# A change to a kernel

A Trainium2 kernel in raw Bass. Each change is traced through the code before it is run; then its result is given, and at the end why.

## The inputs

From the reference program:

~~~python
kernel_name = 'mk_perceiver_d2_seqx_r8_99e5c0'
~~~

The reference program's inputs, by name, type and shape:

~~~text
x: float32 [16, 64, 128]
ctx_1024: float32 [16, 1601, 128]
mask_Bx1x1xS2_ff0: float32 [16, 1, 1, 1601]
L0_xattn_Wq: float32 [128, 128]
L0_xattn_bq: float32 [128]
L0_xattn_Wk: float32 [128, 128]
L0_xattn_bk: float32 [128]
L0_xattn_Wv: float32 [128, 128]
L0_xattn_bv: float32 [128]
L0_attn_W_Q: float32 [128, 128]
L0_attn_W_K: float32 [128, 128]
L0_attn_W_V: float32 [128, 128]
L0_attn_W_o: float32 [128, 128]
L0_ffn_gate: float32 [128, 8]
L0_ffn_experts_w1: float32 [8, 128, 512]
L0_ffn_experts_w2: float32 [8, 512, 128]
L0_ffn_experts_w3: float32 [8, 128, 512]
L1_xattn_cq_w: float32 [128, 128]
L1_xattn_cq_b: float32 [128]
L1_xattn_ck_w: float32 [128, 128]
L1_xattn_ck_b: float32 [128]
L1_xattn_cv_w: float32 [128, 128]
L1_xattn_cv_b: float32 [128]
L1_xattn_co_w: float32 [128, 128]
L1_xattn_co_b: float32 [128]
L1_xattn_co_g: float32 [128]
L1_xattn_co_be: float32 [128]
L1_xattn_sq_w: float32 [128, 128]
L1_xattn_sq_b: float32 [128]
L1_xattn_sk_w: float32 [128, 128]
L1_xattn_sk_b: float32 [128]
L1_xattn_sv_w: float32 [128, 128]
L1_xattn_sv_b: float32 [128]
L1_xattn_so_w: float32 [128, 128]
L1_xattn_so_b: float32 [128]
L1_xattn_so_g: float32 [128]
L1_xattn_so_be: float32 [128]
L1_xattn_fi_w: float32 [128, 512]
L1_xattn_fi_b: float32 [512]
L1_xattn_fo_w: float32 [512, 128]
L1_xattn_fo_b: float32 [128]
L1_xattn_fo_g: float32 [128]
L1_xattn_fo_be: float32 [128]
L1_attn_key: float32 [256, 2, 128]
L1_attn_value: float32 [256, 2, 128]
L1_attn_in_w: float32 [384, 128]
L1_attn_in_b: float32 [384]
L1_attn_out_w: float32 [128, 128]
L1_attn_out_b: float32 [128]
L1_ffn_W_router: float32 [128, 8]
L1_ffn_b_router: float32 [8]
L1_ffn_W1: float32 [8, 128, 512]
L1_ffn_b1: float32 [8, 512]
L1_ffn_W2: float32 [8, 512, 128]
L1_ffn_b2: float32 [8, 128]
~~~

## The kernel

This version passes the check below. Parts that the changes do not touch are left out, as marked.

~~~python
from contextlib import ExitStack
import concourse.bass as bass
from concourse import mybir
F32 = mybir.dt.float32
F32R = mybir.dt.float32r
U32 = mybir.dt.uint32
ALU = mybir.AluOpType
ACT = mybir.ActivationFunctionType
AX = mybir.AxisListType.X
ABSMAX = bass.bass_isa.ReduceOp.max
BATCH, SEQ, DIM = 16, 64, 128
TOKENS = BATCH * SEQ
PAIRS = TOKENS // 128
HEADS, HD = 16, 8
KEYS = 1601
FULL = KEYS // 128
TAIL = KEYS - FULL * 128
KT = FULL + 1
KPAD = KEYS + 1
CHUNKS = [(0, 512), (512, 512), (1024, 512), (1536, KPAD - 1536)]
ROUNDS = PAIRS // 2
EXPERTS, FF = 8, 512
FC = FF // 128
EPS = 1e-5
QMAX = 127.0
ROUND = 12582912.0
NEG = -1e30
# ... lines 28 to 30 left out
    def __init__(self, sem, steps):
        self.sem, self.at, self.n = sem, {s: k + 1 for k, s in enumerate(steps)}, len(steps)
        assert len(self.at) == self.n
        self.steps, self.next = list(steps), 0
    def done(self, ins, step):
        assert self.steps[self.next] == step, (step, self.steps[self.next])
        self.next = (self.next + 1) % self.n
        ins.then_inc(self.sem, 1)
    def value(self, step, i=0):
        return i * self.n + self.at[step]
def build(nc, A, out, scratch, mask_parts):
    ctx = ExitStack()
    with ctx:
        def sb(name, shape, dt=F32):
            return ctx.enter_context(nc.sbuf_tensor(name, shape, dt))
        def sem(name):
            return ctx.enter_context(nc.semaphore(name))
        PS = ctx.enter_context(nc.psum_tensor("PS", [128, 8 * 512], F32))
        def bank(k, n=512, parts=128):
            return PS[0:parts, 512 * k:512 * k + n]
        consts = sb("consts", [128, C_END])
# ... lines 52 to 57 left out
        W = {}
# ... lines 59 to 69 left out
        COLS = {}
# ... lines 71 to 74 left out
        ROWS = {}
# ... lines 76 to 93 left out
        ctxT = sb("ctxT", [128, 2, KPAD])
# ... lines 95 to 105 left out
        KS = [sb("KS0", [128, 4, KPAD], F32R)[:, :, :],
              sb("KS1", [128, 4, KPAD], F32R)[:, :, :]]
        qh, ql = kh[:, 0:TOKENS], kl[:, 0:TOKENS]
        QS = sb("QS", [128, 4, TOKENS], F32R)
        QB = [sb(f"QB{b}", [128, 1024], F32R) for b in range(2)]
        VA = [value_area.rearrange("p (k h c) -> p k h c", k=KT, h=HEADS // 2),
              early[:, :].rearrange("p (k h c) -> p k h c", k=KT, h=HEADS // 2)]
        PT = sb("PT", [128, 2, 1024])
# ... lines 114 to 134 left out
        split_w = [[[QS[:, 2 * j + k, 512 * part:512 * part + 512] for part in range(2)] for k in range(2)] for j in range(2)]
        one = consts[:, C_ONE:C_ONE + 1]
        wcol = sb("wcol", [128, 2, PAIRS])
        top8 = sb("top8", [128, PAIRS, 8])
        topi = sb("topi", [128, PAIRS, 8], U32)
        gates = sb("gates", [128, 4, PAIRS, 2])
        den = sb("den", [128, PAIRS])
        hot = sb("hot", [128, PAIRS, EXPERTS])
        lg = sb("lg", [128, PAIRS, EXPERTS])
        nat_l1 = ctxT[:, :, :].rearrange("p b k -> p (b k)")
        Q_all, K_all = nat_l1[:, 0:TOKENS], nat_l1[:, TOKENS:2 * TOKENS]
        t_all = nat_l1[:, 2 * TOKENS:3 * TOKENS].rearrange("p (t d) -> p t d", t=PAIRS)
        hid = work_area[:, 0:FC * TOKENS].rearrange("p (c n) -> p c n", c=FC)
        V_all = expert_area[:, 0:2 * TOKENS]
        LANE = [dict(kbd=tail_area[:, 0:2048], pr=tail_area[:, 2048:3072], prT=prT[:, :],
                     values=tail_area[:, 3072:3360], bank=0),
                dict(kbd=PT[:, :, :].rearrange("p a n -> p (a n)"), pr=value_area[:, 0:1024],
                     prT=value_area[:, 1024:2048], values=value_area[:, 2048:2336], bank=4)]
        LANE[0].update(q=qT[:, :], smax=smax[:, :], ssum=ssum[:, :])
        LANE[1].update(q=o_sb[:, :], smax=sb("smax1", [128, HEADS])[:, :], ssum=sb("ssum1", [128, HEADS])[:, :])
        X = ctxT[:, :, :].rearrange("p b k -> p (b k)")[:, 0:3 * TOKENS].rearrange("p (s t) -> p s t", s=3)
        Y_all = PT[:, 0, :].rearrange("p (t d) -> p t d", t=PAIRS)
        WiT = early[:, 0:384].rearrange("p (c n) -> p c n", c=3)
        WoT = early[:, 384:512]
        amax = sb("amax", [128, 8])
        gmax = sb("gmax", [128, 8])
        qscale = sb("qscale", [128, 8])
        qinv = sb("qinv", [128, 8])
        unit = sb("unit", [128, 2])
        blank = sb("blank", [128, 1])
        blank_g = sb("blank_g", [128, 6])
        w_tT = prT[0:EXPERTS, :]
        P = {}
        def progress(name, steps):
            P[name] = Progress(sem(name), steps)
        def at(eng, name, step, i=0):
            eng.wait_ge(P[name].sem, P[name].value(step, i))
        loads = sem("weights_loaded")
        first_loads = sem("first_weights_loaded")
        mask_loaded = sem("mask_loaded")
# ... lines 175 to 178 left out
        def link(ins):
            ins.then_inc(dve_link, 1)
            state["links"] += 1
            nc.vector.wait_ge(dve_link, state["base"] + state["links"])
        def vdone(ins, name, step, i=0):
            P[name].done(ins, step)
            at(nc.vector, name, step, i)
        def in_loop(i, per_round, body):
            base, start = state["base"], state["links"]
            state["base"], state["links"] = base + start + i * per_round, 0
            body()
            assert state["links"] == per_round, (state["links"], per_round)
            state["base"], state["links"] = base, start
        def apart():
            nc.vector.memset(blank[:, :], 0.0)
        def apart_g(n, k):
            if not isinstance(n, int):
                nc.gpsimd.tensor_tensor(blank_g[:, k:k + 1], consts[:, 0:1], consts[:, 0:1], ALU.mult)
        V, T, S, G = nc.vector, nc.tensor, nc.scalar, nc.gpsimd
        def mm(o, l, r, start=True, stop=True, **k):
            return T.matmul(o, l, r, start=start, stop=stop, **k)
        def ln_all_vector(r, src, dst):
# ... lines 201 to 205 left out
            V.wait_ge(ln_stats, 2 * PAIRS * (r + 1))
            V.tensor_scalar(var_all[:, :].unsqueeze(2), mv_all[:, :, 1:2], EPS, None, ALU.add).then_inc(ln_var, 1)
            V.wait_ge(ln_rstd, r + 1)
            for t in range(PAIRS):
                V.tensor_scalar(dst[:, t, :], src[:, t, :], mv_all[:, t, 0:1], rstd_all[:, t:t + 1],
                                ALU.subtract, ALU.mult).then_inc(ln_xn, 1)
            V.wait_ge(ln_xn, PAIRS * (r + 1))
        def ln_all_gpsimd(r):
            G.wait_ge(ln_var, r + 1)
            G.tensor_tensor(rstd_all[:, :], var_all[:, :], minus_half.broadcast_to([128, PAIRS]), ALU.pow).then_inc(ln_rstd, 1)
        def transpose_vector(r):
            for h in range(2):
                V.wait_ge(ln_T, 2 * r + h + 1)
                V.tensor_copy(xT_all[:, 512 * h:512 * h + 512], bank(6 + h)).then_inc(ln_xT, 1)
        def transpose_tensor(r, src):
            for h in range(2):
                for t in range(4):
                    last = T.transpose(PS[:, 512 * (6 + h) + 128 * t:512 * (6 + h) + 128 * t + 128], src[:, 4 * h + t, :], ident)
                last.then_inc(ln_T, 1)
# ... lines 225 to 237 left out
        def transpose_heads():
            for h in range(2):
                for t in range(4):
                    last = T.transpose(PS[:, 512 * (6 + h) + 128 * t:512 * (6 + h) + 128 * t + 128], t_all[:, 4 * h + t, :], ident)
                last.then_inc(heads_T, 1)
        def heads_tensor(st, src, wv):
            for g in range(2 * PAIRS):
                for h in range(2):
                    last = mm(PS[64 * h:64 * h + 64, 2048 + 128 * g:2176 + 128 * g], src[:, 64 * g:64 * g + 64], wv)
            P[st + "_p"].done(last, "V")
            at(T, st + "_v", "V")
            T.wait_ge(sum_columns, 2 * int(st[1]) + 2)
            def scores(i, lane):
                L, n = LANE[lane], str(lane)
                at(T, st + "_k" + n, "kbd", i)
                at(T, st + "_g" + n, "kbd", i)
                for g in range(2):
                    for c in range(2):
                        last = mm(PS[SEQ * g:SEQ * g + SEQ, 512 * (L["bank"] + c):512 * (L["bank"] + c) + 512],
                                  L["q"][:, SEQ * g:SEQ * g + SEQ], L["kbd"][:, 1024 * g + 512 * c:1024 * g + 512 * c + 512])
                P[st + "_s" + n].done(last, "s")
            def two_tiles(i):
                for lane in range(2):
                    L, n = LANE[lane], str(lane)
                    at(T, st + "_a" + n, "exp", i)
                    for b in range(8):
                        last = T.transpose(PS[:, 512 * (L["bank"] + 2) + 128 * b:512 * (L["bank"] + 2) + 128 * b + 128],
                                           L["pr"][:, 128 * b:128 * b + 128], ident)
                    P[st + "_p" + n].done(last, "pT")
                    if not (isinstance(i, int) and i == ROUNDS - 1):
                        scores(i + 1, lane)
                    at(T, st + "_a" + n, "pT", i)
                    for g in range(2):
                        for b in range(8):
                            last = mm(PS[SEQ * g:SEQ * g + SEQ, 512 * (L["bank"] + 2) + 18 * b:512 * (L["bank"] + 2) + 18 * b + 18],
                                      L["prT"][:, 128 * b + SEQ * g:128 * b + SEQ * g + SEQ],
                                      L["values"][:, 144 * g + 18 * b:144 * g + 18 * b + 18])
                    P[st + "_o" + n].done(last, "o")
            for lane in range(2):
                scores(0, lane)
            two_tiles(0)
            with T.Fori(0, ROUNDS - 2) as i:
                two_tiles(i + 1)
            two_tiles(ROUNDS - 1)
        def heads_done(eng, st):
            if st == "a1":
                at(eng, st + "_v", "o")
            else:
                for lane in "01":
                    at(eng, st + "_v" + lane, "o", ROUNDS - 1)
        def attn_scalar(st, scale=1.0):
            with S.Fori(0, PAIRS // 2) as i:
                for lane in range(2):
                    at(S, st + f"_v{lane}", "sub", i)
                    P[st + f"_a{lane}"].done(S.activation(LANE[lane]["pr"], LANE[lane]["pr"], ACT.Exp, scale=scale), "exp")
                    P[st + f"_a{lane}"].done(
                        S.activation(LANE[lane]["values"].rearrange("p (b c) -> p b c", c=18)[:, :, 0:16],
                                     V_all[:, bass.ds(512 * i + 256 * lane, 256)].rearrange("p (b c) -> p b c", c=16),
                                     ACT.Copy), "values")
                    at(S, st + f"_p{lane}", "pT", i)
                    b = 512 * (LANE[lane]["bank"] + 2)
                    P[st + f"_a{lane}"].done(S.activation(LANE[lane]["prT"], PS[:, b:b + 1024], ACT.Copy), "pT")
        def spread_keys(eng, dst, tile, g):
            hm = head_mask.unsqueeze(2).broadcast_to([128, HEADS, SEQ])
            src = K_all[:, bass.ds(128 * tile + SEQ * g, SEQ)].unsqueeze(1).broadcast_to([128, HEADS, SEQ])
            return eng.tensor_tensor(dst[:, 1024 * g:1024 * g + 1024].rearrange("p (h k) -> p h k", h=HEADS), src, hm, ALU.mult)
        def attn_gpsimd(st):
            with G.Fori(0, PAIRS // 2) as i:
                for lane in range(2):
                    at(G, st + f"_k{lane}", "q", i)
                    apart_g(i, lane)
                    P[st + f"_g{lane}"].done(spread_keys(G, LANE[lane]["kbd"], 2 * i + lane, 1), "kbd")
        def attn_vector(st, q_bias, k_bias, v_bias, mask):
            for h in range(2):
                at(V, st + "_p", f"q{h}")
                dst = Q_all[:, 512 * h:512 * h + 512]
                if q_bias is None:
                    ins = V.tensor_scalar(dst, bank(h), HD ** -0.5, None, ALU.mult)
                else:
                    ins = V.tensor_scalar(dst, bank(h), q_bias, HD ** -0.5, ALU.add, ALU.mult)
                P[st + "_v"].done(ins, f"q{h}")
            for h in range(2):
                at(V, st + "_p", f"k{h}")
                dst = K_all[:, 512 * h:512 * h + 512]
                if k_bias is None:
                    ins = V.tensor_copy(dst, bank(2 + h))
                else:
                    ins = V.tensor_scalar(dst, bank(2 + h), k_bias, None, ALU.add)
                P[st + "_v"].done(ins, f"k{h}")
            heads_vector(st, mask)
            if v_bias is not None:
                for lane in "01":
                    at(V, st + "_v" + lane, "o", ROUNDS - 1)
                P[st + "_v"].done(V.tensor_tensor(t_all, t_all, v_bias, ALU.add), "o")
            for h in range(2):
                V.wait_ge(heads_T, 2 * int(st[1]) + h + 1)
                V.tensor_copy(K_all[:, 512 * h:512 * h + 512], bank(6 + h)).then_inc(heads_copied, 1)
            at(V, st + "_p", "y")
        def heads_vector(st, mask, unit=None):
            at(V, st + "_p", "V")
            for L in LANE:
                V.tensor_copy(L["values"].rearrange("p (b c) -> p b c", c=18)[:, :, 16:18],
                              consts[:, C_HEAD:C_HEAD + 2].unsqueeze(1).broadcast_to([128, 16, 2])).then_inc(sum_columns, 1)
            vdone(V.tensor_tensor(V_all.rearrange("p (g c) -> p g c", g=2 * PAIRS),
                                  PS[:, 2048:4096].rearrange("p (g c) -> p g c", g=2 * PAIRS),
                                  consts[:, C_VM2:C_VM2 + 128].unsqueeze(1).broadcast_to([128, 2 * PAIRS, 128]), ALU.mult),
                  st + "_v", "V")
            def keys(i, lane):
                L = LANE[lane]
                vdone(V.tensor_copy(L["q"], Q_all[:, bass.ds(256 * i + 128 * lane, 128)]), st + f"_k{lane}", "q", i)
                P[st + f"_k{lane}"].done(spread_keys(V, L["kbd"], 2 * i + lane, 0), "kbd")
            def subtract_max(i, lane):
                L = LANE[lane]
                at(V, st + f"_s{lane}", "s", i)
                sc = PS[:, 512 * L["bank"]:512 * L["bank"] + 1024].rearrange("p (h k) -> p h k", h=HEADS)
                p3 = L["pr"].rearrange("p (h k) -> p h k", h=HEADS)
                if mask is not None:
                    link(V.tensor_tensor(p3, sc, mask.unsqueeze(1).broadcast_to([128, HEADS, SEQ]), ALU.add))
                    sc = p3
                link(V.reduce_max(L["smax"], sc, AX))
                P[st + f"_v{lane}"].done(V.tensor_tensor(p3, sc, L["smax"].unsqueeze(2).broadcast_to([128, HEADS, SEQ]),
                                                         ALU.subtract), "sub")
            def normalise(i, lane):
                L = LANE[lane]
                at(V, st + f"_o{lane}", "o", i)
                blocks = PS[:, 512 * (L["bank"] + 2):512 * (L["bank"] + 2) + 144].rearrange("p (b c) -> p b c", c=18)
                s2 = L["ssum"].rearrange("p (b h) -> p b h", h=2)
                link(V.reciprocal(s2, blocks[:, :, 16:18]))
                if unit is not None:
                    link(V.tensor_scalar(L["ssum"], L["ssum"], unit, None, ALU.mult))
                P[st + f"_v{lane}"].done(
                    V.tensor_tensor(t_all[:, bass.ds(2 * i + lane, 1), :].rearrange("p t (b h d) -> p (t b) h d", b=8, h=2),
                                    blocks[:, :, 0:16].rearrange("p b (h d) -> p b h d", h=2),
                                    s2.unsqueeze(3).broadcast_to([128, 8, 2, HD]), ALU.mult), "o")
            def two_tiles(i):
                for lane in range(2):
                    subtract_max(i, lane)
                    if not (isinstance(i, int) and i == ROUNDS - 1):
                        keys(i + 1, lane)
                    if lane == 1:
                        normalise(i, 0)
                    elif not (isinstance(i, int) and i == 0):
                        normalise(i - 1, 1)
            for lane in range(2):
                keys(0, lane)
            two_tiles(0)
            with V.Fori(0, ROUNDS - 2) as i:
                in_loop(i, PER[st], lambda: two_tiles(i + 1))
            state["links"] += (ROUNDS - 2) * PER[st]
            two_tiles(ROUNDS - 1)
            normalise(ROUNDS - 1, 1)
        def route_tensor(st, r, gate, b2=None):
            for t in range(PAIRS):
                if t % 4 == 0:
                    T.wait_ge(ln_xT, 2 * r + t // 4 + 1)
                last = mm(PS[:, EXPERTS * t:EXPERTS * (t + 1)], xT_all[:, 128 * t:128 * t + 128], gate)
            P[st + "_p"].done(last, "log")
            if b2 is None:
                return
            at(T, st + "_v", "w")
            for t in range(PAIRS):
                last = T.transpose(PS[0:EXPERTS, 1024 + 128 * t:1152 + 128 * t], tok_w[:, t, :], ident)
            P[st + "_p"].done(last, "wT")
            at(T, st + "_v", "wT")
            for t in range(PAIRS):
                last = mm(PS[:, 2048 + 128 * t:2176 + 128 * t], w_tT[:, 128 * t:128 * t + 128], b2)
            P[st + "_p"].done(last, "b2")
        def route_scalar(st):
            at(S, st + "_v", "gap")
            P[st + "_a"].done(S.activation(gates[:, 2, :, :], gates[:, 1, :, :], ACT.Exp), "gate")
        def route_vector(st, bias=None):
            at(V, st + "_p", "log")
            logits = PS[:, 0:EXPERTS * PAIRS].rearrange("p (t e) -> p t e", t=PAIRS)
            if bias is None:
                link(V.tensor_copy(lg[:, :, :], logits))
            else:
                link(V.tensor_tensor(lg[:, :, :], logits, bias.unsqueeze(1).broadcast_to([128, PAIRS, EXPERTS]), ALU.add))
            found = 2 * PAIRS * int(st[1])
            for t in range(PAIRS):
# ... lines 417 to 421 left out
            link(V.tensor_copy(gates[:, 0, :, :], topi[:, :, 0:2]))
            vdone(V.tensor_tensor(gates[:, 1, :, :], top8[:, :, 0:2], top8[:, :, 0:1].broadcast_to([128, PAIRS, 2]), ALU.subtract),
                  st + "_v", "gap")
            at(V, st + "_a", "gate")
            link(V.reduce_sum(den[:, :], gates[:, 2, :, :], AX))
            link(V.reciprocal(den[:, :], den[:, :]))
            link(V.tensor_tensor(gates[:, 3, :, :], gates[:, 2, :, :], den[:, :].unsqueeze(2).broadcast_to([128, PAIRS, 2]), ALU.mult))
            every = [128, PAIRS, EXPERTS]
            for k, dst in enumerate((hot[:, :, :], tok_w[:, :, :])):
                link(V.tensor_tensor(dst, iota8.unsqueeze(1).broadcast_to(every), gates[:, 0, :, k:k + 1].broadcast_to(every), ALU.is_equal))
                link(V.tensor_tensor(dst, dst, gates[:, 3, :, k:k + 1].broadcast_to(every), ALU.mult))
            vdone(V.tensor_tensor(tok_w[:, :, :], tok_w[:, :, :], hot[:, :, :], ALU.add), st + "_v", "w")
        CH = range(FC)
        JT = [(j, t) for j in range(2) for t in range(2)]
        EXPERT_STEPS = []
# ... lines 437 to 439 left out
        def step_name(kind, n, c):
            return "%s%d%d" % (kind, *JT[n]) + ("" if c is None else str(c))
        def moe_progress(name, gated):
            progress(name + "_p", [step_name(*step) for step in EXPERT_STEPS])
            progress(name + "_a", [step_name(*step) for step in EXPERT_STEPS if step[0] == "h"])
            progress(name + "_v", ["w0", "w1"] + [step_name(*step) for step in EXPERT_STEPS if gated or step[0] == "y"])
            progress(name + "_x", ["hi", "lo"])
            progress(name + "_g", [f"{w}{part}{j}" for j in range(2) for w in (("w1", "w3") if gated else ("w1",))
                                   for part in ("hi", "lo")])
            P[name + "_w"] = [sem(name + f"_weights{j}") for j in range(2)]
        def moe_gpsimd(name, gated, i):
            for j in range(2):
                G.wait_ge(P[name + "_w"][j], 48 * i + 48)
                for k, w in enumerate((w1, w3) if gated else (w1,)):
                    hi, lo = split_w[j][k]
                    P[name + "_g"].done(G.tensor_tensor(hi, w[:, j, :], one.broadcast_to([128, FF]), ALU.mult), f"w{2 * k + 1}hi{j}")
                    at(G, name + "_g", f"w{2 * k + 1}hi{j}", i)
                    P[name + "_g"].done(G.tensor_tensor(lo, w[:, j, :], hi, ALU.subtract), f"w{2 * k + 1}lo{j}")
        def split_tokens(name, r):
            V.wait_ge(ln_xT, 2 * r + 2)
            vdone(V.tensor_copy(split_x[0], xT_all[:, :]), name + "_x", "hi")
            P[name + "_x"].done(V.tensor_tensor(split_x[1], xT_all[:, :], split_x[0], ALU.subtract), "lo")
        def moe_load(name, srcs, e, j):
            W1, W3, W2, B1 = srcs
            ld = P[name + "_w"][j]
            def dma(dst, src):
                nc.sync.dma_start(dst, src).then_inc(ld, 16)
            dma(w1[:, j, :], W1[bass.ds(e, 1), :, :].rearrange("e h f -> (e h) f"))
            dma(w2[:, j, :, :], W2[bass.ds(e, 1), :, :].rearrange("e (c p) n -> p (e c) n", p=128))
            if W3 is not None:
                dma(w3[:, j, :], W3[bass.ds(e, 1), :, :].rearrange("e h f -> (e h) f"))
            else:
                dma(b1[:, j, :], B1[bass.ds(e, 1), :].rearrange("e (c p) -> p (e c)", p=128))
        def moe_sync(sp, name, srcs):
            for j in range(2):
                moe_load(name, srcs, j, j)
            with sp.Fori(0, EXPERTS // 2 - 1) as i:
                for j in range(2):
                    at(sp, name + "_p", f"y{j}1", i)
                    moe_load(name, srcs, 2 * i + 2 + j, j)
# ... lines 480 to 509 left out
        def moe_scalar(name, gated, i):
            for kind, n, c in EXPERT_STEPS:
                if kind == "y":
                    continue
                at(S, name + "_p", step_name("h", n, c), i)
                if gated:
                    ins = S.activation(g_act[:, c % 2, :], bank(2 * (c % 2)), ACT.Silu)
                else:
                    j = JT[n][0]
                    ins = S.activation(hidT[n % 2][:, c, :], bank(2 * (c % 2)), ACT.Relu, bias=b1[:, j, c:c + 1])
                P[name + "_a"].done(ins, step_name("h", n, c))
        def moe_vector(name, gated, i):
            for j in range(2):
                vdone(V.tensor_copy(wcol[:, j, :].unsqueeze(2), tok_w[:, :, bass.ds(2 * i + j, 1)]), name + "_v", f"w{j}", i)
# ... lines 524 to 528 left out
                        P[name + "_v"].done(V.tensor_tensor(hidT[n % 2][:, c, :], g_act[:, c % 2, :],
                                                            bank(2 * (c % 2) + 1), ALU.mult), step_name("h", n, c))
# ... lines 531 to 540 left out
        QUANT = ["wi", "wo", "X", "Q", "O", "Y"]
        TG = [(0, 4), (4, 4), (8, 4), (12, 1)]
        progress("pre_p", ["WqT", "WvT"])
        progress("pre_v", ["WqT", "WvT"])
        CT = [(b, g) for b in range(2) for g in range(4)]
# ... lines 546 to 553 left out
        for st in ("a0", "a1", "a2"):
# ... lines 555 to 564 left out
        for st in ("r0", "r1"):
# ... lines 566 to 575 left out
        CS = range(len(CHUNKS))
        MAXIMA = [(p, c) for p in range(8) for c in CS]
# ... lines 578 to 599 left out
        mask_stacked = sem("mask_stacked")
        ctxT_loaded = [sem(f"ctxT_loaded{q}") for q in range(2)]
        qs_stacked = sem("qs_stacked")
        ks_stacked = [sem(f"ks_stacked{g}") for g in range(4)]
        nm_stacked = sem("nm_stacked")
        mask_split = sem("mask_split")
        mask_padded = sem("mask_padded")
        mask_saved = sem("mask_saved")
        moe_progress("e0", True)
        moe_progress("e1", False)
        progress("qw_v", ["wi", "wo", "quantised", "wiT"])
        progress("qw_p", ["wiT", "woT"])
        progress("qx_p", [f"X{s}{h}" for s in range(3) for h in range(2)])
        progress("qx_v", ["X", "Q", "O", "Y", "x"])
        progress("q_all", ["wi", "wo", "X", "Q", "O", "Y"])
        progress("qo_v", ["Xint", "Oint"])
        progress("qo_p", ["y"])
        stored = sem("stored")
        x_updated = sem("x_updated")
        consts_ready = sem("consts_ready")
        stacks_ready = sem("stacks_ready")
        ctx.enter_context(nc.allow_non_contiguous_dma(reason="bias columns"))
        block = ctx.enter_context(nc.Block())
        ctx_in = A["ctx_1024"]
        x_view = A["x"].rearrange("b s d -> (b s) d").rearrange("(t p) d -> p t d", p=128)
        out_view = out.rearrange("b s d -> (b s) d").rearrange("(t p) d -> p t d", p=128)
        WLOADS = []
        for name, t in W.items():
            src = A[name]
            if name == "L1_xattn_fo_w":
                src = src.rearrange("(c p) n -> p c n", p=128)
# ... lines 631 to 638 left out
        FIRST = [w for w in WLOADS if w[0] in (W["L0_xattn_Wq"], W["L0_xattn_Wk"], W["L0_xattn_Wv"],
                                               COLS["L0_xattn_bq"], COLS["L0_xattn_bk"], ROWS["L0_xattn_bv"])]
        WLOADS = [w for w in WLOADS if w not in FIRST]
        N_W = len(WLOADS) + 16
        def pairs(eng, pair):
            with eng.Fori(0, 3) as i:
                pair(2 * i, 0)
                pair(2 * i + 1, 1)
            pair(6, 0)
            pair(7, 1)
        def slots(eng, slot):
            for n in (-2, -1, 0, 1):
                slot(n, n % 2)
            with eng.Fori(0, 5) as i:
                slot(2 * i + 2, 0)
                slot(2 * i + 3, 1)
            for n in (12, 13, 14, 15, 16):
                slot(n, n % 2)
        BESIDE = {k: ([], None) for k in range(KT)}
# ... lines 658 to 662 left out
        def present(item, n):
            c = isinstance(n, int)
            if item == "sum":
                return not (c and n < 1)
            if item[0] == "k":
                return not (c and n > 13)
            return not (c and (n < -1 or n > 14))
        def maxima(n, k, part=None):
            m = [item for item in BESIDE[k][0] if present(item, n)]
            return m if part is None else (m[:2], m[2:])[part]
        def side(n, k):
            item = BESIDE[k][1]
            return [item] if item and present(item, n) else []
# ... lines 676 to 695 left out
        def load_pair(n, q):
            for b in range(2):
                row = ctx_in[bass.ds(2 * n + b, 1), :, :].rearrange("b k d -> (b k) d")
                nc.sync.dma_start(ctx_nat[q][:, b, 0:FULL, :], row[0:FULL * 128, :].rearrange("(p t) d -> p t d", t=FULL)
                                  ).then_inc(ctx_loaded[q], 16)
                nc.sync.dma_start(ctx_nat[q][0:TAIL, b, FULL, :], row[FULL * 128:KEYS, :]).then_inc(ctx_loaded[q], 16)
        def load_context(n, q):
            nc.sync.dma_start(ctxT[:, q, 0:KEYS], scratch[bass.ds(n, 1), :, :].rearrange("b p k -> (b p) k")
                              ).then_inc(ctxT_loaded[q], 16)
        def sync_slot(n, q):
            c = isinstance(n, int)
            if not (c and n > 14):
# ... lines 708 to 712 left out
                nc.sync.dma_start(stack[98:100, :, :].bitcast(F32),
                                  mask_parts[:, bass.ds(n + 1, 1), :].broadcast_to([2, 4, KPAD])).then_inc(mask_stacked, 16)
                for g in range(4):
                    for k, src in enumerate((kh, kh, kl)):
# ... lines 717 to 726 left out
        def _(sp):
            sp.dma_start(x[:, :, :], x_view).then_inc(x_loaded, 16)
            sp.dma_start(consts[:, :], A["consts"]).then_inc(consts_loaded, 16)
            for t, src in FIRST:
                sp.dma_start(t[:, :], src).then_inc(first_loads, 16)
# ... lines 732 to 747 left out
            def save(n):
                for b in range(2):
                    at(sp, "ct_a", f"ct{b}3", n)
                    sp.dma_start(scratch[bass.ds(2 * n + b, 1), :, :].rearrange("b p k -> (b p) k"), ctxT[:, b, 0:KEYS]
                                 ).then_inc(ctxT_saved[b], 16)
            def save_and_load(n, q):
                save(n + 1)
                at(sp, "ca_p", "pc", n)
                load_pair(n + 2, q)
# ... lines 757 to 770 left out
            sp.wait_ge(stacks_ready, 3)
            for g in range(4):
                for k, src in enumerate((qh, ql, qh)):
                    sp.dma_start(QS[32 * k:32 * k + 32, g, :].bitcast(F32), src[32 * g:32 * g + 32, :].bitcast(F32)
                                 ).then_inc(qs_stacked, 16)
            for n in (-1, 0, 1):
                sync_slot(n, n % 2)
            with sp.Fori(0, 5) as i:
                sync_slot(2 * i + 2, 0)
                sync_slot(2 * i + 3, 1)
            for n in (12, 13, 14, 15):
                sync_slot(n, n % 2)
            sp.wait_ge(P["e0_v"].sem, 4 * P["e0_v"].n)
            heads_done(sp, "a2")
            moe_sync(sp, "e1", (A["L1_ffn_W1"], None, A["L1_ffn_W2"], A["L1_ffn_b1"]))
            sp.wait_ge(P["e1_v"].sem, 4 * P["e1_v"].n)
            sp.dma_start(out_view, x[:, :, :]).then_inc(stored, 16)
            sp.wait_ge(stored, 16)
            for b in range(2):
                sp.wait_ge(ctxT_saved[b], 16 * PAIRS)
        @block.gpsimd
        def _(g):
            G.memset(co_w[:, :, :], 0.0)
            G.memset(cv_b[:, :], 0.0).then_inc(consts_ready, 1)
            g.wait_ge(consts_loaded, 16)
            ln_all_gpsimd(0)
            g.wait_ge(mask_loaded, 16)
            G.memset(mask_sb[:, KEYS:KPAD], NEG).then_inc(mask_padded, 1)
            g.wait_ge(mask_padded, 1)
            tiles = "b (t p) -> b t p"
            perm_in = mask_sb[:, 0:FULL * 128].rearrange("b (p t) -> b t p", t=FULL)
            G.tensor_copy(mask_hi[:, 0:FULL * 128].rearrange(tiles, t=FULL), perm_in).then_inc(mask_padded, 1)
            G.tensor_copy(mask_hi[:, FULL * 128:KPAD], mask_sb[:, FULL * 128:KPAD]).then_inc(mask_split, 1)
# ... lines 804 to 809 left out
            def all_max(k, step, stage):
                at(G, stage, step)
                P["q_all"].done(G.partition_all_reduce(gmax[:, k:k + 1], amax[:, k:k + 1], 128, ABSMAX),
                                QUANT[k])
            all_max(0, "wi", "qw_v")
# ... lines 815 to 817 left out
            ln_all_gpsimd(2)
            with g.Fori(0, EXPERTS // 2) as i:
                moe_gpsimd("e0", True, i)
            g.wait_ge(P["e0_v"].sem, 4 * P["e0_v"].n)
            G.memset(VA[0], 1.0).then_inc(consts_ready, 1)
# ... lines 823 to 825 left out
            def slot(n, q):
                c = isinstance(n, int)
                if not (c and (n < -1 or n > 14)):
# ... lines 829 to 831 left out
                    P["qb_g"].done(G.tensor_tensor(QB[1 - q][:, :].rearrange("p (g h q) -> p g h q", g=4, h=4),
                                   QS[:, :, bass.ds(SEQ * (n + 1), SEQ)].unsqueeze(2).broadcast_to([128, 4, 4, SEQ]),
                                   consts[:, C_QM:C_QM + 4].unsqueeze(1).unsqueeze(3).broadcast_to([128, 4, 4, SEQ]),
                                   ALU.mult), "qb")
# ... lines 836 to 865 left out
        def _(act):
            act.wait_ge(first_loads, 16 * len(FIRST))
            act.wait_ge(consts_loaded, 16)
            def copy_context(b, g, n):
                if g == 0 and not (isinstance(n, int) and n < 1):
                    act.wait_ge(ctxT_saved[b], 16 * n)
                    at(S, "ca_p", "s", n - 1)
                at(S, "ct_p", f"ct{b}{g}", n)
                w = 512 if g < 3 else TAIL
                P["ct_a"].done(S.activation(ctxT[:, b, 512 * g:512 * g + w], bank(4 + g % 2, w), ACT.Copy), f"ct{b}{g}")
            def pair(n, q):
                for m, (b, g) in enumerate(CT):
                    if m == 3:
                        at(S, "ca_v", "max", n)
                        P["ca_a"].done(S.activation(P0, PS[:, 0:KEYS], ACT.Exp, bias=l0s[:, 3:4],
                                                    scale=float(DIM) ** -0.5, accum_out=l0s[:, 4:5]), "exp")
                    if not (isinstance(n, int) and n > 6):
                        copy_context(b, g, n + 1)
# ... lines 884 to 892 left out
            with act.Fori(0, EXPERTS // 2) as i:
                moe_scalar("e0", True, i)
            act.wait_ge(P["e0_v"].sem, EXPERTS // 2 * P["e0_v"].n)
            S.activation(QS[:, :, :].rearrange("p g t -> p (g t)"), consts[:, C_QROW:C_QROW + 1].broadcast_to([128, 4 * TOKENS]),
                         ACT.Copy).then_inc(stacks_ready, 1)
# ... lines 898 to 949 left out
        def _(pe):
# ... lines 951 to 981 left out
            def probabilities(g, n):
                if g == 0:
                    at(T, "ca_a", "exp", n)
                if g >= 2:
                    at(T, "ca_v", f"p{g - 2}", n)
                k0, k = TG[g]
                rows = 128 if g < 3 else TAIL
                for j in range(k):
                    o = 512 * (6 + g % 2) + 128 * j
                    last = T.transpose(PS[0:rows, o:o + 128], P0[:, (k0 + j) * 128:(k0 + j) * 128 + rows], ident)
                P["ca_p"].done(last, f"p{g}")
# ... lines 993 to 1137 left out
                for c in range(FC):
                    last = mm(PS[:, 2048 + 128 * t:2048 + 128 * t + 128], hid[:, c, 128 * t:128 * t + 128],
                              W["L1_xattn_fo_w"][:, c, :], start=c == 0, stop=c == FC - 1)
            P["ff_p"].done(last, "fy")
            at(T, "qw_v", "quantised")
            for c in range(3):
                last = T.transpose(bank(c, 128), W["L1_attn_in_w"][:, c, :], ident)
            P["qw_p"].done(last, "wiT")
            P["qw_p"].done(T.transpose(bank(3, 128), W["L1_attn_out_w"][:, :], ident), "woT")
            pe.wait_ge(ln_xn, 8 * PAIRS)
            transpose_tensor(6, u_all)
            pe.wait_ge(ln_xT, 14)
            for s_ in range(3):
                for h in range(2):
                    P["qx_p"].done(mm(bank(2 * s_ + h), WiT[:, s_, :], xT_all[:, 512 * h:512 * h + 512]), f"X{s_}{h}")
            at(T, "qo_v", "Xint")
            heads_tensor("a2", X[:, 2, :], ident)
            at(T, "qo_v", "Oint")
            transpose_heads()
            pe.wait_ge(heads_copied, 6)
            for t in range(PAIRS):
                last = mm(PS[:, 128 * t:128 * t + 128], K_all[:, 128 * t:128 * t + 128], WoT)
            P["qo_p"].done(last, "y")
            pe.wait_ge(ln_xn, 9 * PAIRS)
            transpose_tensor(7, u_all)
            route_tensor("r1", 7, W["L1_ffn_W_router"][:, :], W["L1_ffn_b2"][:, :])
            at(T, "r1_v", "end")
            at(T, "e1_x", "lo")
            with pe.Fori(0, EXPERTS // 2) as i:
                moe_tensor("e1", False, i)
        @block.vector
        def _(dve):
# ... lines 1170 to 1177 left out
            def rows_of(name):
                return ROWS[name][:, :].unsqueeze(1).broadcast_to([128, PAIRS, 128])
            x_now = x[:, :, :]
            ln_all_vector(0, x, u_all)
# ... lines 1182 to 1190 left out
            def copy_queries(n, q):
                P["qk_v"].done(V.tensor_copy(l0qk[:, q, :], l0qk_all[:, bass.ds(128 * n, 128)]), "qk")
            def pair(n, q, meanwhile=None):
                at(V, "ca_p", "s", n)
                link(V.reduce_max(l0s[:, 1:2], PS[:, 0:KEYS], AX))
                qb = qb_all[:, bass.ds(n, 1)]
                link(V.tensor_tensor(l0s[:, 2:3], l0s[:, 1:2], qb, ALU.add))
# ... lines 1198 to 1214 left out
            def quant_scale(k):
                at(V, "q_all", QUANT[k])
                link(V.tensor_scalar(qscale[:, k:k + 1], gmax[:, k:k + 1], 1.0 / QMAX, 1e-8, ALU.mult, ALU.max))
                link(V.reciprocal(qinv[:, k:k + 1], qscale[:, k:k + 1]))
            def quantise(t, k):
                link(V.tensor_scalar(t, t, qinv[:, k:k + 1], ROUND, ALU.mult, ALU.add))
                link(V.tensor_scalar(t, t, ROUND, QMAX, ALU.subtract, ALU.min))
                return V.tensor_scalar(t, t, -QMAX - 1.0, None, ALU.max)
            def largest(k, src):
                return V.reduce_max(amax[:, k:k + 1], src, AX, apply_absolute_value=True)
            def weights_largest():
                dve.wait_ge(loads, 16 * N_W)
                vdone(largest(0, wi), "qw_v", "wi")
                vdone(largest(1, wo), "qw_v", "wo")
            def weights_quantised():
                quant_scale(0)
                link(quantise(wi, 0))
                quant_scale(1)
                vdone(quantise(wo, 1), "qw_v", "quantised")
# ... lines 1234 to 1237 left out
                def two_pairs():
                    pair(2 * i, 0)
                    pair(2 * i + 1, 1)
# ... lines 1241 to 1260 left out
            def add_bias(b):
                link(V.tensor_tensor(u_all[:, :, :], u_all[:, :, :], rows_of(b), ALU.add))
            def post_norm(y, g, be, r):
                link(V.tensor_tensor(t_all, y, u_all[:, :, :], ALU.add))
                ln_all_vector(r, t_all, t_all)
                link(V.tensor_tensor(t_all, t_all, rows_of(g), ALU.mult))
                return V.tensor_tensor(u_all[:, :, :], t_all, rows_of(be), ALU.add)
            def beside(item, n, q):
# ... lines 1269 to 1286 left out
                elif item[0] == "m":
                    p, c = int(item[1]), int(item[2])
                    at(V, "max_p", item, n + 1)
                    P["max_v"].done(V.reduce_max(mx[:, p, c:c + 1], bank((4 * p + c) % 2, CHUNKS[c][1]), AX), item)
            def slot(n, q):
                for k in range(KT):
                    passed = side(n, k - 1) if k else []
                    for item in passed + maxima(n, k) if k == 2 else maxima(n, k, 0) + passed + maxima(n, k, 1):
                        beside(item, n, q)
            ln_all_vector(3, x, u_all)
            transpose_vector(3)
            for h in range(2):
                at(V, "q3_p", f"q{h}")
                vdone(V.tensor_scalar(PT[:, 0, 512 * h:512 * h + 512], bank(h), COLS["L1_xattn_cq_b"][:, 0:1], HD ** -0.5,
                                      ALU.add, ALU.mult), "q3_v", f"qf{h}")
            dve.wait_ge(mask_saved, 32)
            vdone(V.tensor_copy(qh, PT[:, 0, :]), "q3_v", "qh")
# ... lines 1304 to 1318 left out
            link(post_norm(y8, "L1_xattn_fo_g", "L1_xattn_fo_be", 6))
            V.tensor_tensor(x_now, x_now, u_all[:, :, :], ALU.add).then_inc(x_updated, 1)
            dve.wait_ge(x_updated, 1)
            at(V, "qw_p", "woT")
            for c in range(3):
                link(V.tensor_copy(WiT[:, c, :], bank(c, 128)))
            vdone(V.tensor_copy(WoT, bank(3, 128)), "qw_v", "wiT")
            ln_all_vector(7, x, u_all)
            transpose_vector(6)
            for s_ in range(3):
                for h in range(2):
                    at(V, "qx_p", f"X{s_}{h}")
                    link(V.tensor_scalar(X[:, s_, :].rearrange("p (s l) -> p l s", l=BATCH)[:, 8 * h:8 * h + 8, :],
                                         bank(2 * s_ + h).rearrange("p (l s) -> p l s", s=SEQ), qscale[:, 0:1],
                                         COLS["L1_attn_in_b"][:, s_:s_ + 1], ALU.mult, ALU.add))
            Xf = X[:, :, :].rearrange("p s t -> p (s t)")
            vdone(largest(2, Xf), "qx_v", "X")
            quant_scale(2)
            link(quantise(Xf, 2))
            link(V.tensor_scalar(X[:, 0, :], X[:, 0, :], qscale[:, 2:3], HD ** -0.5, ALU.mult, ALU.mult))
            vdone(largest(3, X[:, 0, :]), "qx_v", "Q")
            quant_scale(3)
            link(quantise(X[:, 0, :], 3))
            vdone(V.tensor_tensor(unit[:, 0:1], qscale[:, 2:3], qscale[:, 3:4], ALU.mult), "qo_v", "Xint")
            heads_vector("a2", block_mask, qscale[:, 2:3])
            for lane in "01":
                at(V, "a2_v" + lane, "o", ROUNDS - 1)
            Of = t_all.rearrange("p t d -> p (t d)")
            vdone(largest(4, Of), "qx_v", "O")
            quant_scale(4)
            vdone(quantise(Of, 4), "qo_v", "Oint")
            link(V.tensor_tensor(unit[:, 1:2], qscale[:, 1:2], qscale[:, 4:5], ALU.mult))
            for h in range(2):
                dve.wait_ge(heads_T, 4 + h + 1)
                V.tensor_copy(K_all.rearrange("p (l s) -> p s l", l=BATCH)[:, 32 * h:32 * h + 32, :],
                              bank(6 + h).rearrange("p (s l) -> p s l", l=BATCH)).then_inc(heads_copied, 1)
            at(V, "qo_p", "y")
            link(V.scalar_tensor_tensor(Y_all, PS[:, 0:1024].rearrange("p (t d) -> p t d", t=PAIRS), unit[:, 1:2],
                                        rows_of("L1_attn_out_b"), ALU.mult, ALU.add))
            Yf = Y_all.rearrange("p t d -> p (t d)")
            vdone(largest(5, Yf), "qx_v", "Y")
            quant_scale(5)
            link(quantise(Yf, 5))
            xf = x[:, :, :].rearrange("p t d -> p (t d)")
            vdone(V.scalar_tensor_tensor(xf, Yf, qscale[:, 5:6], xf, ALU.mult, ALU.add), "qx_v", "x")
            ln_all_vector(8, x, u_all)
            transpose_vector(7)
            split_tokens("e1", 7)
            route_vector("r1", router_b[:, :])
            at(V, "r1_p", "wT")
            vdone(V.tensor_copy(w_tT, PS[0:EXPERTS, 1024:2048]), "r1_v", "wT")
            at(V, "r1_p", "b2")
            vdone(V.tensor_tensor(x_now, x_now, PS[:, 2048:3072].rearrange("p (t d) -> p t d", t=PAIRS), ALU.add), "r1_v", "end")
            with dve.Fori(0, EXPERTS // 2) as i:
                in_loop(i, PER["e1"], lambda: moe_vector("e1", False, i))
SCHEDULE = ((1, "sum", 0), (2, "v0", 3), (3, "v1", 4), (4, "v2", 4), (5, "v3", 4), (6, "k0", 4),
            (7, "k1", 4), (8, "k2", 4), (9, "k3", 5), (10, "nm", 0))
PER = {"ca": 8, "a0": 6, "e0": 12, "a1": 4, "a2": 8, "e1": 12}
def constants():
# ... lines 1378 to 1382 left out
    ch = np.arange(128)[None] // HD
    c[:, C_VM2:C_VM2 + 128] = ch % 2 == p[:, None] // 64
    c[:, C_CAUSAL:C_CAUSAL + 64] = np.where(np.arange(64)[None] <= p[:, None] % 64, 0.0, NEG)
    c[:, C_BLK:C_BLK + 64] = np.where(np.arange(64)[None] // BATCH == (p[:, None] % 64) // BATCH, 0.0, NEG)
# ... lines 1387 to 1396 left out
NAMES = [
# ... lines 1398 to 1406 left out
def kernel(**inputs):
# ... lines 1408 to 1413 left out
    aps = {name: nc.dram_tensor("in_" + name, a.shape, F32, kind="ExternalInput").ap() for name, a in arrays.items()}
    out = nc.dram_tensor("out_0", (BATCH, SEQ, DIM), F32, kind="ExternalOutput").ap()
    scratch = nc.dram_tensor("context_transposed", (BATCH, 128, KEYS), F32, kind="Internal").ap()
    mask_parts = nc.dram_tensor("mask_parts", (2, BATCH, KPAD), F32, kind="Internal").ap()
# ... lines 1418 to 1421 left out
~~~

## The check

Each version is built for the chip and then run in the instruction-level simulator with its race detector on. The run must end, and the outputs must be finite and agree with the reference within bounds. A version can fail by a data race, a semaphore race, a deadlock, NaN or inf, wrong values, a read of memory that it has not written, or a refusal by the build. The simulator fills memory that was never written with NaN and refuses most reads of bytes that still belong to an earlier tile.

## Change 1, to the kernel above

~~~diff
--- before.py
+++ after.py
@@ -156,6 +156,7 @@
         Y_all = PT[:, 0, :].rearrange("p (t d) -> p t d", t=PAIRS)
         WiT = early[:, 0:384].rearrange("p (c n) -> p c n", c=3)
         WoT = early[:, 384:512]
+        xmax = sb("xmax", [128, 3])
         amax = sb("amax", [128, 8])
         gmax = sb("gmax", [128, 8])
         qscale = sb("qscale", [128, 8])
@@ -324,6 +325,7 @@
                 else:
                     ins = V.tensor_scalar(dst, bank(2 + h), k_bias, None, ALU.add)
                 P[st + "_v"].done(ins, f"k{h}")
+            at(V, st + "_v", "k1")
             heads_vector(st, mask)
             if v_bias is not None:
                 for lane in "01":
@@ -334,14 +336,9 @@
                 V.tensor_copy(K_all[:, 512 * h:512 * h + 512], bank(6 + h)).then_inc(heads_copied, 1)
             at(V, st + "_p", "y")
         def heads_vector(st, mask, unit=None):
-            at(V, st + "_p", "V")
             for L in LANE:
                 V.tensor_copy(L["values"].rearrange("p (b c) -> p b c", c=18)[:, :, 16:18],
                               consts[:, C_HEAD:C_HEAD + 2].unsqueeze(1).broadcast_to([128, 16, 2])).then_inc(sum_columns, 1)
-            vdone(V.tensor_tensor(V_all.rearrange("p (g c) -> p g c", g=2 * PAIRS),
-                                  PS[:, 2048:4096].rearrange("p (g c) -> p g c", g=2 * PAIRS),
-                                  consts[:, C_VM2:C_VM2 + 128].unsqueeze(1).broadcast_to([128, 2 * PAIRS, 128]), ALU.mult),
-                  st + "_v", "V")
             def keys(i, lane):
                 L = LANE[lane]
                 vdone(V.tensor_copy(L["q"], Q_all[:, bass.ds(256 * i + 128 * lane, 128)]), st + f"_k{lane}", "q", i)
@@ -380,6 +377,11 @@
                         normalise(i - 1, 1)
             for lane in range(2):
                 keys(0, lane)
+            at(V, st + "_p", "V")
+            vdone(V.tensor_tensor(V_all.rearrange("p (g c) -> p g c", g=2 * PAIRS),
+                                  PS[:, 2048:4096].rearrange("p (g c) -> p g c", g=2 * PAIRS),
+                                  consts[:, C_VM2:C_VM2 + 128].unsqueeze(1).broadcast_to([128, 2 * PAIRS, 128]), ALU.mult),
+                  st + "_v", "V")
             two_tiles(0)
             with V.Fori(0, ROUNDS - 2) as i:
                 in_loop(i, PER[st], lambda: two_tiles(i + 1))
@@ -612,7 +614,7 @@
         progress("qx_p", [f"X{s}{h}" for s in range(3) for h in range(2)])
         progress("qx_v", ["X", "Q", "O", "Y", "x"])
         progress("q_all", ["wi", "wo", "X", "Q", "O", "Y"])
-        progress("qo_v", ["Xint", "Oint"])
+        progress("qo_v", ["V", "Oint"])
         progress("qo_p", ["y"])
         stored = sem("stored")
         x_updated = sem("x_updated")
@@ -783,9 +785,10 @@
             sp.wait_ge(P["e0_v"].sem, 4 * P["e0_v"].n)
             heads_done(sp, "a2")
             moe_sync(sp, "e1", (A["L1_ffn_W1"], None, A["L1_ffn_W2"], A["L1_ffn_b1"]))
-            sp.wait_ge(P["e1_v"].sem, 4 * P["e1_v"].n)
-            sp.dma_start(out_view, x[:, :, :]).then_inc(stored, 16)
-            sp.wait_ge(stored, 16)
+            for t in range(2):
+                at(sp, "e1_v", f"y1{t}", EXPERTS // 2 - 1)
+                sp.dma_start(out_view[:, 4 * t:4 * t + 4, :], x[:, 4 * t:4 * t + 4, :]).then_inc(stored, 16)
+            sp.wait_ge(stored, 32)
             for b in range(2):
                 sp.wait_ge(ctxT_saved[b], 16 * PAIRS)
         @block.gpsimd
@@ -1150,7 +1153,7 @@
             for s_ in range(3):
                 for h in range(2):
                     P["qx_p"].done(mm(bank(2 * s_ + h), WiT[:, s_, :], xT_all[:, 512 * h:512 * h + 512]), f"X{s_}{h}")
-            at(T, "qo_v", "Xint")
+            at(T, "qo_v", "V")
             heads_tensor("a2", X[:, 2, :], ident)
             at(T, "qo_v", "Oint")
             transpose_heads()
@@ -1331,15 +1334,17 @@
                     link(V.tensor_scalar(X[:, s_, :].rearrange("p (s l) -> p l s", l=BATCH)[:, 8 * h:8 * h + 8, :],
                                          bank(2 * s_ + h).rearrange("p (l s) -> p l s", s=SEQ), qscale[:, 0:1],
                                          COLS["L1_attn_in_b"][:, s_:s_ + 1], ALU.mult, ALU.add))
-            Xf = X[:, :, :].rearrange("p s t -> p (s t)")
-            vdone(largest(2, Xf), "qx_v", "X")
+                link(V.reduce_max(xmax[:, s_:s_ + 1], X[:, s_, :], AX, apply_absolute_value=True))
+            vdone(V.reduce_max(amax[:, 2:3], xmax[:, :], AX), "qx_v", "X")
             quant_scale(2)
-            link(quantise(Xf, 2))
+            vdone(quantise(X[:, 2, :], 2), "qo_v", "V")
+            link(quantise(X[:, 0, :], 2))
             link(V.tensor_scalar(X[:, 0, :], X[:, 0, :], qscale[:, 2:3], HD ** -0.5, ALU.mult, ALU.mult))
             vdone(largest(3, X[:, 0, :]), "qx_v", "Q")
+            link(quantise(X[:, 1, :], 2))
             quant_scale(3)
             link(quantise(X[:, 0, :], 3))
-            vdone(V.tensor_tensor(unit[:, 0:1], qscale[:, 2:3], qscale[:, 3:4], ALU.mult), "qo_v", "Xint")
+            link(V.tensor_tensor(unit[:, 0:1], qscale[:, 2:3], qscale[:, 3:4], ALU.mult))
             heads_vector("a2", block_mask, qscale[:, 2:3])
             for lane in "01":
                 at(V, "a2_v" + lane, "o", ROUNDS - 1)
~~~

### Trace

1. Hunks in order.
 - a: new SBUF buffer `xmax`, [128, 3] fp32, 12 bytes per partition.
 - b: in `attn_vector`, a DVE wait for `st_v` step `k1` before `heads_vector`.
 - c and d: in `heads_vector`, the wait `at(V, st + "_p", "V")` and the masked copy of banks 4-7 to `V_all` move from the front to after `keys(0, 0)` and `keys(0, 1)`. This holds for a2 and every stage calling `attn_vector`.
 - e and g: step `Xint` of `qo_v` becomes `V`, in the list and in the PE wait.
 - f: the final store becomes two DMAs of `x[:, 4t:4t+4, :]`, gated by `y10` and `y11` of round 3; `stored` is awaited at 32.
 - h: the maximum of X is taken per s into `xmax`; X is quantised in the order 2, 0, 1; the `unit` product becomes a link.

2. `xmax`: who writes it before the read? For s=0, 1, 2, two linked `tensor_scalar` ops fill X[:, s, :], then `link(V.reduce_max(xmax[:, s_:s_ + 1], X[:, s_, :], AX, apply_absolute_value=True))` writes column s. Each link makes DVE wait for completion. All three columns exist before `V.reduce_max(amax[:, 2:3], xmax[:, :], AX)`. The columns are nonnegative, so leaving out the absolute value the second time changes nothing. Free-axis reductions of [128,1024] and [128,3] in SBUF are legal on DVE. Max over the parts equals max over 3072 elements, so `amax[:, 2:3]` is the same number. GpSimd reads it only after `at(G, stage, step)` for `qx_v` "X", still signalled by this op's own completion.

3. Is every third of X quantised once, and before use? `vdone(quantise(X[:, 2, :], 2), "qo_v", "V")` takes s=2, then s=0 is quantised and scaled by qscale2 and HD**-0.5, all linked. `largest(3, X[:, 0, :])` signals "Q"; then s=1 is quantised with `qinv[:, 2:3]`, which `quant_scale(2)` set earlier. `quant_scale(3)` follows and X[:, 0] is quantised again. The arithmetic per element is the old one. GpSimd's reduction of column 3 touches `amax` and `gmax`, while DVE works on X[:, 1]; no bytes are shared. The removed name `Xf` has no other printed use; `Of` and `Yf` are separate names.

4. Can PE start V for a2 too early? PE waits `at(T, "qo_v", "V")`, value 1, then reads only X[:, 2, :] and `ident`. The increment rides on the final `ALU.max` of the quantisation, whose two predecessors were linked, so all of X[:, 2, :] has landed. PE writes columns 2048 to 4095, banks 4-7. The latest DVE reads of those banks are X20 and X21 in 4 and 5 and the `transpose_vector(6)` copies in 6 and 7. The former were linked before this point and the latter waited by `pe.wait_ge(ln_xT, 14)`. Between the V signal and DVE's own V wait, DVE touches no PSUM. Closed.

5. Does anything overwrite X[:, 2, :] while PE reads it? `t_all` is nat_l1 columns 2048:3072, which are exactly X[:, 2, :]. Its first write in this stage is `normalise(0, 0)`, inside `two_tiles(0)`. That comes after `at(V, st + "_p", "V")` in program order, and the wait names the last of the V matmuls. `keys(0, lane)` writes only q, which is `qT` or `o_sb`, and kbd, in `tail_area` or PT. `K_all` is X[:, 1, :] and `Q_all` is X[:, 0, :]; both are only read.

6. What did the front wait on `st_p` "V" order for the code now ahead of it? The sum-column copies write `tail_area` 3072:3360 and `value_area` 2048:2336; keys write q and half 0 of kbd; GpSimd then writes half 1.
 - Earlier PE readers of these bytes: for a0-like stages DVE has waited for PE step `k1`, and for a2 for `X21`. MATMULs complete in program order, so all PE work before those is finished. Only the V matmuls remain uncovered.
 - In a2 their operands are ctxT and constants, disjoint by the printed names.
 - In the `attn_vector` stages the source and weight are chosen in `attn_tensor`, which is left out, and the allocations of `xT_all`, `tail_area`, `qT` and `o_sb` are in left-out lines. `xT_all` and the projection weights are separate names from the lane buffers; no printed line makes them alias. This stays the unseen part.

7. Is K complete when it is now read sooner? In `attn_vector` the Q and K evacuations use `P[st + "_v"].done(...)` with no DVE wait. Formerly the later `vdone(..., "V")` supplied one. The added `at(V, st + "_v", "k1")` covers q0, q1, k0, k1: the increments are on one strict FIFO engine and the steps are asserted in order. DVE `keys` then reads Q_all and K_all safely. GpSimd waits `at(G, st + "_k0", "q", 0)`, incremented after that DVE wait, so its read of K_all is ordered as well. For a2 the corresponding writes are linked.

8. Semaphore values and progress cycles: DVE now runs sum_columns (+2), k0 q, k0 kbd, k1 q, k1 kbd, then V. PE runs its V matmuls, signals `_p` V, waits `_v` V, waits sum_columns 2*s+2, then kbd from DVE and GpSimd, then scores. DVE's keys wait for nothing from PE, so V is reached; no cycle arises. Scores write banks 0,1 and 4,5 only after `_v` V, hence after DVE's read of banks 4-7. A middle round i=2 is unchanged: `subtract_max` waits s before `keys(i + 1)` replaces kbd. The last round issues no keys.
 ScalarE reads `V_all` only after `_v0` "sub" of round 0, which DVE issues behind the completed V copy.

9. Do links in loops still agree? For a2, mask and unit give 2 links per subtract and 2 per normalise, two lanes, 8 = `PER["a2"]`. The extra links in the X section are outside any loop and are counted in `state`. `qo_v` steps are V, then Oint, matching the calls in order. `unit[:, 0:1]` is now a linked write.

10. The store: ungated `e1_v` steps are w0, w1 and the y steps. With JT order these are y00, y01, y10, y11, so n=6. For round 3, y10 gives 18+5=23 and y11 gives 24, the old final value. Is half 0 of x final at 23? The left-out lines of `moe_vector` hold the adds. The name y{j}{t} covers half t of the tokens and `JT` makes the only later step y11, on half 1. `PER["e1"]` of 12 equals 4 steps times 3 links, consistent with four tile adds per step, the last carrying the increment. DVE then writes x[:, 4:8] while DMA 0 reads x[:, 0:4], disjoint bytes. DMA 1 waits for 24. The two DMAs share `stored`, but the only wait is 32, the full total, so no partial count can satisfy it. The pair covers all eight tiles of `out_view`.

11. Operand legality and space: the moved and added ops start at partition 0 with 4-byte dtypes, so no quadrant mismatch arises. The total of SBUF cannot be formed from printed lines; 12 bytes is small.

12. Weighing: no fault was reached. The riskiest new access is the early writing of q, kbd and sum columns under PE's V matmuls. In a2 the operands X[:, 2, :] and `ident` close it; K visibility is closed by `at(V, st + "_v", "k1")`. What remains is an unseen alias in `attn_tensor`'s inputs and the exact y step in `moe_vector`. The forecast is that the version should pass; a data race would be the likeliest failure.

Verdict before the run: it passes the check (chance of passing: 87 in 100).

### Result

The version passed the check.

## Why change 1 passed

A near version failed with a data race:

~~~text
RaceCondition: Single-core race (core 0)
READ(ctxT) without proper synchronization with prior op WRITE(ctxT) which is DVE instruction #170, but this READ is only synchronized with DVE instructions through #169.
Prior Instruction I-6752 : DVE TensorScalarPtr wait:S[a0_p]>=1 out=[dt.float32@ctxT_set:[[3204, 128], [1, 512]]] in=[dt.float32@PS_set:[[4096, 128], [1, 512]], 0.3535533905932738] op0=AluOpType.mult reverse0=False op1=AluOpType.bypass reverse1=False apply_transpose=False is_tensor_scalar_addr=False is_scalar_tensor_tensor=False is_tensor_tensor_scan=False negate_second_output=False  update:S[a0_v]++1
[cut]
~~~

From that version to this one:

~~~diff
--- before.py
+++ after.py
@@ -326,4 +326,5 @@
                     ins = V.tensor_scalar(dst, bank(2 + h), k_bias, None, ALU.add)
                 P[st + "_v"].done(ins, f"k{h}")
+            at(V, st + "_v", "k1")
             heads_vector(st, mask)
             if v_bias is not None:
~~~

The easiest place to break was `attn_vector`. Its Q and K evacuations signal with `P[st + "_v"].done(...)`, which increments but makes DVE wait for nothing.

In the kernel before the change, `vdone(V.tensor_tensor(V_all...` stood before `keys(0, lane)`, and its wait on the later step `V` covered q0 to k1. The change moves that `vdone` behind the keys. The added `at(V, st + "_v", "k1")` now supplies the wait before `Q_all` and `K_all` are read.

The near version lacks only that line. Its message names the prior write: a DVE op with `wait:S[a0_p]>=1`, factor 0.3535533905932738 (`HD ** -0.5`), output [3204, 128] by 512 at the start of ctxT, and `update:S[a0_v]++1`. That is the q0 evacuation, since 2 * 1602 = 3204. The reader is cut off; it is likely the `V.tensor_copy(L["q"], Q_all[...])` of `keys(0, 0)`.

The rule is in the message: the read was synchronised with DVE only through #169, and the write is #170. The Trainium skill's VectorE page agrees that DVE's DRAIN does not make a same-engine read-after-write safe without a semaphore. For a2 the corresponding writes are linked. Chip behaviour was not run.

The trace in hindsight. Step 7 decided it: it saw that the Q and K evacuations have no DVE wait, that the moved `vdone` used to give one, and that the `k1` wait replaces it for DVE and, through the `q` step, for GpSimd.

The recounts hold: 8 links for a2, n = 6, 18 + 5 = 23 and 24 for the two stores, and 32 for `stored`.

Step 6 rested on the left-out `attn_tensor` and buffer allocations. Step 10 rested on the left-out `moe_vector`; its reading of the 12 links and of the increment's place was inferred. The pass settles for the simulator that no race came from an alias under the V matmuls or from storing the first half of x at 23.

To carry over. To carry this over as a rule: when a block containing a same-engine completion wait is moved later in a raw kernel, list every earlier write that this wait covered and check that each read now ahead of it is still covered by a wait or an explicit drain, also when reader and writer are both DVE instructions.
